# Multi-head cross-attention with output projection, residual addition and layer normalisation

A Trainium2 kernel in raw Bass, and a series of changes to it. Each change is traced through the code, then its result is given.

The kernel runs eight batches of twelve units, where a unit is one group of four heads against one third of the 375 context rows. The tensor engine writes plain scores into `mx_bank` for the row maxima, shifted scores into `st_bank`, and from unit `WIDE` on shifted scores into the four banks of `wide_ring`. The vector engine reduces the maxima in `head_max`, the scalar engine takes the exponentials into `p_tile`, and `values` accumulates the weighted sums in `pv_bank`, except one group of the last batch in `mx_bank[2]`. Projections, transposes and the output product share banks through the lists in `JOBS`, where `claim` waits until the bank's previous job has been read. Hand-written semaphores such as `exp_done`, `max_read`, `pv_done` and `o_raw_ready` order all engines.

## The inputs

The reference program's inputs, by name, type and shape:

~~~text
x: float32 [8, 112, 256]
ctx_1024: float32 [8, 375, 256]
L0_xattn_W_qkv: float32 [768, 256]
L0_xattn_b_qkv: float32 [768]
L0_xattn_W_o: float32 [256, 256]
L0_xattn_b_o: float32 [256]
L0_xattn_ln_gamma: float32 [256]
L0_xattn_ln_beta: float32 [256]
~~~

## The kernel

This version passes the check below. Parts that the changes do not touch are left out, as marked.

~~~python
from contextlib import ExitStack
import numpy as np
import concourse.bass as bass
from concourse import mybir
F32 = mybir.dt.float32
F32R = mybir.dt.float32r
ACT = mybir.ActivationFunctionType
ALU = mybir.AluOpType
AX_X = mybir.AxisListType.X
B, Q, KV, D, H, DK = 8, 112, 375, 256, 16, 16
EPS = 1e-5
PART = 128
EC = D // PART
NC = 3
KC = KV // NC
KVP = KV + 1
NP = H // 2
NG = H // 4
UNITS = NG * NC
GB = 3
VW = DK + 1
SIDES = 2 * DK
KROW = NP * KVP
Q_STACKS = ((0, 1), (1, 3), (3, 6), (6, B))
NQ = len(Q_STACKS)
HP = NP // 2
SPREAD = PART // SIDES
PRODUCTS = ((0, 0), (0, 1), (1, 0))
AHEAD, V_AHEAD = 3, 2
VR = V_AHEAD + 1
PR = 3 * NC
MR = 3
U_OUT, U_OT, U_BIAS, U_Q, U_CONTEXT = 0, 6, 0, 11, 5
U_K = ((9, 11), (8, 10))
U_V = (2, 3, 4)
HALF = UNITS // 2
NORM_WITH = {3: 0, 4: 1, 5: 2, 6: 3, 7: 5}
U_MT = (8, 7, 6, 6, 6, 6, 5)
EARLY_HEADS = 16
EARLY_JOBS = {1: ("Q", 1, 0), 3: ("Q", 1, 1), 5: ("V", 1, 0), 7: ("V", 1, 1), 9: ("MT", 0, 0), 10: ("V", 1, 2),
              13: ("K", 2, 0), 15: ("K", 2, 1)}
FIRST_JOBS = {1: (("MT", 0, 1),), 5: (("Q", 2, 0),), 6: (("Q", 2, 1),)}
S0_JOBS = [("Q", 0, 0), ("K", 1, 0), ("V", 1, 0), ("MT", 0, 0)]
S1_JOBS = [("Q", 0, 1), ("K", 1, 1), ("V", 1, 1)]
M0_JOBS = [("K", 0, 0), ("V", 0, 0), ("Q", 1, 0), ("K", 2, 0), ("V", 2, 0), ("Q", 2, 0), ("K", 3, 0)]
M1_JOBS = [("K", 0, 1), ("V", 0, 1), ("Q", 1, 1), ("K", 2, 1), ("MT", 0, 1), ("V", 2, 1), ("Q", 2, 1), ("MT", 1), ("K", 3, 1)]
for _i in range(1, B - V_AHEAD):
    if _i == 2:
        M1_JOBS.append(("BIAS",))
    if _i >= 3:
        M1_JOBS.append(("OUT", _i - 3))
    M0_JOBS.append(("V", _i + V_AHEAD, 0))
    M1_JOBS.append(("V", _i + V_AHEAD, 1))
    M0_JOBS.append(("MT", _i + 1))
    M1_JOBS.append(("OT", _i - 1))
    if _i + AHEAD < B:
        M0_JOBS.append(("K", _i + AHEAD, 0))
        M1_JOBS.append(("K", _i + AHEAD, 1))
    if _i in (1, 2):
        M0_JOBS.append(("Q", 3, _i - 1))
M0_JOBS += [("OT", 5), ("MT", 7), ("OT", 6), ("OT_LAST", 0), ("OT_LAST", 2)]
M1_JOBS += [("OUT", 3), ("ONT", 4), ("OUT", 4), ("OUT", 5), ("ONT", 6), ("OUT", 6), ("OUT", B - 1)]
X0_JOBS = [("ONT_HALF", 0), ("ONT_HALF", 1)]
X1_JOBS = [("OT_LAST", 1)]
JOBS = (M0_JOBS, M1_JOBS, S0_JOBS, S1_JOBS, X0_JOBS, X1_JOBS)
HEADS = (2, 2, 2, 1, 2, 1, 1, 1, 2, 1, 1, 1)
FIRST_HEADS = ((2, 2, 2, 2, 2, 2, 2, 2, 1, 1, 1, 1), (2, 2, 2, 2, 2, 2, 1, 1, 1, 1, 1, 1))
MAX_HEADS = []
for _n in range(B * UNITS):
    _h = MAX_HEADS[-1].stop if MAX_HEADS else EARLY_HEADS
    _i, _u = divmod(_n, UNITS)
    MAX_HEADS.append(range(_h, min(B * H, _h + (FIRST_HEADS[_i] if _i < len(FIRST_HEADS) else HEADS)[_u])))
assert MAX_HEADS[-1].stop == B * H
def build(nc, x_nat, xT, ctxT, wT, woT, b_cols, bv_cols, b_o, gamma, beta, out):
    ctx = ExitStack()
    with ctx:
        def sb(name, shape, dt=F32):
            return ctx.enter_context(nc.sbuf_tensor(name, shape, dt))
        def sem(name):
            return ctx.enter_context(nc.semaphore(name))
        pw = sb("pw", [PART, PR * 4 * Q])
        w_raw = pw[:, 0:EC * 3 * D].rearrange("p (e n) -> p e n", e=EC)
        p_tile = pw[:, :].rearrange("p (r j q) -> p r j q", r=PR, j=4)
        w_hl = [sb(f"w_hl{s}", [PART, EC, 3 * D], F32R) for s in range(2)]
        wo = sb("wo", [PART, EC, D])
        x_space = sb("x_space", [PART, B * D])
        x_raw = x_space[:, 0:EC * B * Q].rearrange("p (e n) -> p e n", e=EC)
        xb = x_space[0:Q, :].rearrange("q (b d) -> q b d", b=B)
        k_stack = [sb(f"k_stack{i}", [PART, NP, KVP], F32R) for i in range(3)]
        c_raw = [sb(f"c_raw{i}", [PART, EC, KVP]) for i in range(2)]
        c_hl = [sb(f"c_hl{i}", [PART, 2, EC, KVP], F32R) for i in range(2)]
        k_hl = [sb(f"k_hl{i}", [PART, 2, 2, KVP], F32R) for i in range(2)]
        k_full = sb("k_full", [PART, 2, KVP])
# ... lines 94 to 96 left out
        x_hl = (q_stack[3][:, :, :, :, :].rearrange("p s a b q -> p (s a b q)")[:, 0:2 * EC * B * Q]
                .rearrange("p (s e n) -> p s e n", s=2, e=EC))
        v_sb = [sb(f"v_sb{i}", [PART, NC, H, VW]) for i in range(VR)]
        ident = sb("ident", [PART, PART])
        bqk = sb("bqk", [PART, 4])
        bv = sb("bv", [PART, EC])
        bo_rows = sb("bo_rows", [Q, D])
        g_rows = sb("g_rows", [Q, D])
        be_rows = sb("be_rows", [Q, D])
        mx = [sb(f"mx{i}", [Q, 2, NP]) for i in range(2)]
        shift = [sb(f"shift{i}", [2 * NP, 2, Q], F32R) for i in range(2)]
        o_raw = [sb(f"o_raw{i}", [PART, NG * Q]) for i in range(2)]
        bv_rows = o_raw[1][:, 0:EC * Q].rearrange("p (e q) -> p e q", e=EC)
        shift_half = [sb(f"shift_half{t}", [NP, 2, Q], F32R) for t in range(2)]
        rden = sb("rden", [Q, H, 1])
        o_norm = [sb(f"o_norm{i}", [Q, H, DK]) for i in range(2)]
        o_normT = [sb(f"o_normT{i}", [PART, EC, Q]) for i in range(2)]
        z = [sb(f"z{i}", [Q, D]) for i in range(2)]
        stats = sb("stats", [Q, 6])
        mv = [sb(f"mv{i}", [Q, 2]) for i in range(2)]
        var_eps = sb("var_eps", [Q, 1])
        minus_half = sb("minus_half", [Q, 1])
        rstd = sb("rstd", [Q, 1])
        yo = [sb(f"yo{i}", [Q, D]) for i in range(2)]
        def bank(name):
            return ctx.enter_context(nc.psum_tensor(name, [PART, 512], F32))
        st_bank = [bank(f"st_bank{i}") for i in range(2)]
        mx_bank = [bank(f"mx_bank{i}") for i in range(MR)]
        pv_bank = bank("pv_bank")
        m_bank = [bank(f"m_bank{i}") for i in range(2)] + st_bank + mx_bank[0:2]
        bqk_in, bv_in, const_in, xb_in = sem("bqk_in"), sem("bv_in"), sem("const_in"), sem("xb_in")
        w_in = [sem(f"w_in{k}") for k in range(3)]
        x_in = [sem(f"x_in{g}") for g in range(NQ)]
        c_in = [sem(f"c_in{i}") for i in range(2)]
        q_in = [[sem(f"q_in{k}_{side}") for side in range(2)] for k in range(NQ)]
        k_in = [[sem(f"k_in{i}_{t}") for t in range(2)] for i in range(3)]
        shift_in = [sem(f"shift_in{i}") for i in range(2)]
        half_in = [sem(f"half_in{t}") for t in range(2)]
        stored = [sem(f"stored{i}") for i in range(2)]
        w_hi, w_lo, wv_lo, x_hi, x_lo = sem("w_hi"), sem("w_lo"), sem("wv_lo"), sem("x_hi"), sem("x_lo")
        c_hi, c_lo, c_pad = sem("c_hi"), sem("c_lo"), sem("c_pad")
        ident_clear, ident_ready = sem("ident_clear"), sem("ident_ready")
        pv_clear = sem("pv_clear")
        k_ones = [sem(f"k_ones{i}") for i in range(3)]
        q_clear = [sem(f"q_clear{k}") for k in range(NQ)]
        v_ones, bv_ready = sem("v_ones"), sem("bv_ready")
        m_full = [sem(f"m_full{i}") for i in range(len(JOBS))]
        q_hi, q_lo, k_hi, k_lo = sem("q_hi"), sem("q_lo"), sem("k_hi"), sem("k_lo")
        k_taken = sem("k_taken")
        v_ready = sem("v_ready")
        max_full, max_read = sem("max_full"), sem("max_read")
        shift_hi, shift_ready = sem("shift_hi"), sem("shift_ready")
        st_full, exp_done, pv_done = sem("st_full"), sem("exp_done"), sem("pv_done")
        o_raw_ready, rden_ready = sem("o_raw_ready"), sem("rden_ready")
        o_norm_ready, o_normT_ready = sem("o_norm_ready"), sem("o_normT_ready")
        bias_ready, xb_ready = sem("bias_ready"), sem("xb_ready")
        z_ready, stats_ready, mv_ready = sem("z_ready"), sem("stats_ready"), sem("mv_ready")
        half_ready, var_ready = sem("half_ready"), sem("var_ready")
        last_taken = [sem(f"last_taken{k}") for k in range(3)]
        last_norm, half_normT = sem("last_norm"), sem("half_normT")
        last_scaled, last_ready = sem("last_scaled"), sem("last_ready")
        rstd_ready, y_ready, y_scaled, yo_ready = sem("rstd_ready"), sem("y_ready"), sem("y_scaled"), sem("yo_ready")
        W_ORDER = (1, 0, 2)
        WIDE = UNITS * (B - 2) + 4
        wide_ring = mx_bank[0:2] + st_bank
        PV_AT = {WIDE: (B - 2, 0), WIDE + 4: (B - 2, 1), WIDE + 6: (B - 2, 2), WIDE + 8: (B - 2, 3),
                 WIDE + 12: (B - 1, 0), WIDE + 16: (B - 1, 1), WIDE + 18: (B - 1, 2)}
        LAST = (slice(0, 2), slice(2, 3), slice(3, 4))
        def pv_of(b, g):
            return pv_bank if b < B - 1 or g != NG // 2 else mx_bank[2]
        def take_last(copy, k):
            at = slice(LAST[k].start * Q, LAST[k].stop * Q)
            copy(o_raw[(B - 1) % 2][:, at], pv_of(B - 1, LAST[k].start)[:, at]).then_inc(last_taken[k], 1)
        def st_of(n):
            return st_bank[n % 2] if n < WIDE else wide_ring[(n - WIDE) % len(wide_ring)]
        WARM = 4
        def q_stack_of(b):
            return [b0 <= b < b1 for b0, b1 in Q_STACKS].index(True)
        def m_job(*job):
            m = [job in jobs for jobs in JOBS].index(True)
            return m, JOBS[m].index(job)
        last_read = {
            "Q": lambda k, t: (q_lo, 2 * k + t + 1),
            "K": lambda b, t: (k_lo, 2 * b + t + 1) if b < AHEAD else (k_taken, 2 * (b - AHEAD) + t + 1),
            "V": lambda b, n: (v_ready, 2 * b + n + 1),
            "BIAS": lambda: (bias_ready, 1),
            "MT": lambda b, *half: ((o_normT_ready, NORM_WITH[b] + 1) if b in NORM_WITH else
                                    (shift_ready, half[0] + 1 if b == 0 else b + 2)),
            "OT": lambda b: (o_norm_ready, b + 1),
            "ONT": lambda b: (o_normT_ready, b + 1),
            "OUT": lambda b: (z_ready, b + 1),
            "OT_LAST": lambda k: (last_norm, k + 1),
            "ONT_HALF": lambda k: (half_normT, k + 1),
        }
        def wait_full(eng, *job):
            m, n = m_job(*job)
            eng.wait_ge(m_full[m], n + 1)
            return m_bank[m]
        def q_pair(a):
            return 2 * (a % HP) + a // HP
        def q_parts(k):
            return q_first if k == 0 else q_hl
        def q_width(k):
            return (Q_STACKS[k][1] - Q_STACKS[k][0]) * Q
        def q_rows(k):
            return slice(Q_STACKS[k][0] * Q, Q_STACKS[k][1] * Q)
# ... lines 203 to 215 left out
        def stack_shift_half(queue, t, part):
            row = SPREAD * (part + 1) - 1
            to = q_stack[0][row:row + 1, :, :, 0, :].rearrange("p s a q -> p (s a) q")
            queue.dma_start(to[:, t:2 * NP:2, :].bitcast(F32),
                            shift_half[t][:, part, :].bitcast(F32)).then_inc(half_in[t], 16)
        block = ctx.enter_context(nc.Block())
        @block.sync
        def _(sp):
# ... lines 224 to 226 left out
            def load_x(k):
                sp.dma_start(x_raw[:, :, q_rows(k)], xsrc[:, :, q_rows(k)]).then_inc(x_in[k], 16)
            def load_context(b):
                if b >= 2:
                    sp.wait_ge(c_lo, b - 1)
                sp.dma_start(c_raw[b % 2][:, :, 0:KV], csrc[:, :, b, :]).then_inc(c_in[b % 2], 16)
            def load_w(k):
                sp.dma_start(w_raw[:, :, k * D:(k + 1) * D], wsrc[:, :, k * D:(k + 1) * D]).then_inc(w_in[k], 16)
# ... lines 235 to 243 left out
            def stack_k(b, t):
                sp.wait_ge(k_hi, 2 * b + t + 1)
                sp.wait_ge(k_lo, 2 * b + t + 1)
                if b >= 3:
                    sp.wait_ge(st_full, UNITS * (b - 2))
                else:
                    sp.wait_ge(k_ones[b], 1)
                for slot, part in enumerate((0, 1, 0)):
# ... lines 252 to 256 left out
            def store(b):
                if b < B - 1:
                    sp.wait_ge(yo_ready, b + 1)
                else:
                    sp.wait_ge(last_ready, 1)
                sp.dma_start(out[b], yo[b % 2][:, :]).then_inc(stored[b % 2], 16)
# ... lines 263 to 283 left out
            for i in range(B):
# ... lines 285 to 291 left out
                if i in (0, 3):
                    for side in range(2):
                        stack_q(sp, 2 if i == 0 else 3, side)
                if i >= 3:
                    store(i - 3)
# ... lines 297 to 316 left out
            def context_lo(b):
                pool.wait_ge(c_hi, b + 1)
                nc.gpsimd.tensor_tensor(c_hl[b % 2][:, 1, :, :], c_raw[b % 2][:, :, :],
                                        c_hl[b % 2][:, 0, :, :].bitcast(F32), op=ALU.subtract).then_inc(c_lo, 1)
# ... lines 321 to 331 left out
            def clear_q():
                for t in range(2):
                    wait_full(pool, "Q", 3, t)
                for side in range(2):
                    for a in range(NP):
                        last = nc.gpsimd.memset(q_stack[3][:, side, a, :, :].bitcast(F32), 0.0)
                last.then_inc(q_clear[3], 1)
            def subtract_k(b, t):
                pool.wait_ge(k_hi, 2 * b + t + 1)
                nc.gpsimd.tensor_tensor(k_hl[b % 2][:, 1, t, :], k_full[:, t, :], k_hl[b % 2][:, 0, t, :].bitcast(F32),
                                        op=ALU.subtract).then_inc(k_lo, 1)
            def bias_into_x(half):
                pool.wait_ge(bias_ready, 1)
                pool.wait_ge(xb_in, 16)
                for b in range(B // 2 * half, B // 2 * (half + 1)):
                    nc.gpsimd.tensor_tensor(xb[:, b, :], xb[:, b, :], bo_rows[:, :], op=ALU.add).then_inc(xb_ready, 1)
            pool.wait_ge(half_ready, 1)
            def load_rest():
                for tile, source in ((bv, bv_cols), (wo, woT.rearrange("(e p) n -> p e n", p=PART))):
                    pool.dma_start(tile[:], source).then_inc(bv_in, 16)
                for tile, source in ((bo_rows, b_o), (g_rows, gamma), (be_rows, beta)):
                    pool.dma_start(tile[:], source.partition_broadcast(Q)).then_inc(const_in, 16)
                pool.wait_ge(x_lo, NQ)
                pool.dma_start(xb[:, :, :], x_nat.rearrange("b q d -> q b d")).then_inc(xb_in, 16)
# ... lines 356 to 397 left out
        def _(act):
            wsrc = wT.rearrange("(e p) n -> p e n", p=PART)
            def load_w(k):
                act.dma_start(w_raw[:, :, k * D:(k + 1) * D], wsrc[:, :, k * D:(k + 1) * D]).then_inc(w_in[k], 16)
            load_w(1)
            act.dma_start(bqk[:, :], b_cols).then_inc(bqk_in, 16)
            def x_hi_part(k):
                act.wait_ge(x_in[k], 16)
                nc.scalar.copy(x_hl[:, 0, :, q_rows(k)], x_raw[:, :, q_rows(k)]).then_inc(x_hi, 1)
            def w_hi_part(k):
                act.wait_ge(w_in[k], 16)
                nc.scalar.copy(w_hl[0][:, :, k * D:(k + 1) * D], w_raw[:, :, k * D:(k + 1) * D]).then_inc(w_hi, 1)
            def context_hi(b):
                act.wait_ge(c_in[b % 2], 16 * (b // 2 + 1))
                if b < 2:
                    act.wait_ge(c_pad, b + 1)
                else:
                    wait_full(act, "V", b - 2, 1)
                nc.scalar.copy(c_hl[b % 2][:, 0, :, :], c_raw[b % 2][:, :, :]).then_inc(c_hi, 1)
# ... lines 417 to 426 left out
            def k_hi_part(b, t):
                src = wait_full(act, "K", b, t)
                if b >= 2:
                    act.wait_ge(k_in[(b - 2) % 3][t], 48 * ((b - 2) // 3 + 1))
                nc.scalar.activation(k_hl[b % 2][:, 0, t, :], src[:, 0:KVP], ACT.Identity,
                                     bias=bqk[:, 2 + t:3 + t]).then_inc(k_hi, 1)
# ... lines 433 to 441 left out
            def v_part(b, n):
                src = wait_full(act, "V", b, n)
                if b >= VR:
                    act.wait_ge(pv_done, NG * (b - VR + 1))
                else:
                    act.wait_ge(v_ones, b + 1)
                c0, chunks = (0, 2) if n == 0 else (2, 1)
                nc.scalar.copy(v_sb[b % VR][0:KC, c0:c0 + chunks, :, 0:DK],
                               src[0:KC, 0:chunks * D].rearrange("p (c h d) -> p c h d", c=chunks, h=H)
                               ).then_inc(v_ready, 1)
# ... lines 452 to 481 left out
            def take_o(b):
                act.wait_ge(pv_done, NG * (b + 1))
                if b == 1:
                    wait_full(act, "BIAS")
                if b >= 2:
                    m, n = m_job("OT", b - 2)
                    act.wait_ge(m_full[m], n + 1)
                nc.scalar.copy(o_raw[b % 2][:, :], pv_bank[:, 0:NG * Q]).then_inc(o_raw_ready, 1)
            def take_first_half():
                act.wait_ge(pv_done, NG * (B - 1) + LAST[0].stop)
                wait_full(act, "OT", B - 3)
                take_last(nc.scalar.copy, 0)
            def take_half_t(k):
                src = wait_full(act, "ONT_HALF", k)
                nc.scalar.copy(o_normT[(B - 1) % 2][:, k, :], src[:, 0:Q]).then_inc(half_normT, 1)
            def take_o_norm_t(b, *job):
                src = wait_full(act, *job)
                if job[0] == "MT":
                    act.wait_ge(shift_ready, job[1] + 2)
                nc.scalar.copy(o_normT[b % 2][:, :, :],
                               src[:, 0:EC * Q].rearrange("p (k q) -> p k q", k=EC)).then_inc(o_normT_ready, 1)
            for i in range(B):
                for u in range(UNITS):
                    n = UNITS * i + u
                    act.wait_ge(st_full, n + 1)
                    if n >= PR:
                        act.wait_ge(pv_done, (n - PR) // NC + 1)
                    nc.scalar.activation(
                        p_tile[0:KC, n % PR, :, :],
                        st_of(n)[0:KC, 0:4 * Q].rearrange("p (j q) -> p j q", j=4),
                        ACT.Exp, scale=float(DK) ** -0.5).then_inc(exp_done, 1)
                    if u == 1 and i == 0:
                        act.wait_ge(shift_ready, 2)
                        for part in range(2):
                            stack_shift_half(act, 1, part)
                    if u == 1 and i >= 1:
                        take_o(i - 1)
                    if i + V_AHEAD < B and u in U_V[1:]:
                        v_part(i + V_AHEAD, u - U_V[1])
                    if i == 0 and u in (5, 6):
                        q_hi_part(2, u - 5)
                    if i + AHEAD < B and u in U_K[min(i, 1)]:
                        take_k(i + AHEAD, U_K[min(i, 1)].index(u))
                    if u == U_Q and i in (1, 2):
                        q_hi_part(3, i - 1)
                    if u == U_CONTEXT and i + AHEAD + 1 < B:
                        context_hi(i + AHEAD + 1)
                    if i + 1 < B and u == min(U_MT[i] + 1, UNITS - 1):
                        if i + 1 in NORM_WITH:
                            take_o_norm_t(NORM_WITH[i + 1], "MT", i + 1)
                    if u == 3 and i == 6:
                        take_o_norm_t(4, "ONT", 4)
                    if u == 6 and i == B - 1:
                        take_o_norm_t(B - 2, "ONT", B - 2)
                    if u == 9 and i == B - 1:
                        take_first_half()
            act.wait_ge(pv_done, NG * B)
            take_last(nc.scalar.copy, 2)
            take_half_t(0)
            take_half_t(1)
        @block.vector
        def _(dve):
            for i in range(2):
                nc.vector.memset(c_raw[i][:, :, KV:KVP], 0.0).then_inc(c_pad, 1)
            nc.vector.memset(v_sb[0][:, :, :, :], 1.0).then_inc(v_ones, 1)
            nc.vector.memset(pv_bank[:, :], 0.0).then_inc(pv_clear, 1)
            def x_lo_part(k):
                dve.wait_ge(x_hi, k + 1)
                at = q_rows(k)
                nc.vector.tensor_tensor(x_hl[:, 1, :, at], x_raw[:, :, at], x_hl[:, 0, :, at].bitcast(F32),
                                        op=ALU.subtract).then_inc(x_lo, 1)
            def w_lo_part(k):
                dve.wait_ge(w_hi, W_ORDER.index(k) + 1)
                at = slice(k * D, (k + 1) * D)
                nc.vector.tensor_tensor(w_hl[1][:, :, at], w_raw[:, :, at], w_hl[0][:, :, at].bitcast(F32),
                                        op=ALU.subtract).then_inc(w_lo, 1)
            def context_lo(b):
                dve.wait_ge(c_hi, b + 1)
                nc.vector.tensor_tensor(c_hl[b % 2][:, 1, :, :], c_raw[b % 2][:, :, :],
                                        c_hl[b % 2][:, 0, :, :].bitcast(F32), op=ALU.subtract).then_inc(c_lo, 1)
            def q_lo_part(k, t):
# ... lines 563 to 565 left out
                nc.vector.scalar_tensor_tensor(
                    out=q_parts(k)[:, 1, t, 0:n, :],
                    in0=m_bank[m][:, 0:q_width(k)].rearrange("p (b q) -> p b q", b=n),
                    scalar=bqk[:, t:t + 1], in1=q_parts(k)[:, 0, t, 0:n, :].bitcast(F32),
                    op0=ALU.add, op1=ALU.subtract).then_inc(q_lo, 1)
            def k_lo_part(b, t):
                m, _ = m_job("K", b, t)
                dve.wait_ge(k_hi, 2 * b + t + 1)
                nc.vector.scalar_tensor_tensor(
                    out=k_hl[b % 2][:, 1, t, :], in0=m_bank[m][:, 0:KVP], scalar=bqk[:, 2 + t:3 + t],
                    in1=k_hl[b % 2][:, 0, t, :].bitcast(F32), op0=ALU.add, op1=ALU.subtract).then_inc(k_lo, 1)
            def bias_rows():
                src = wait_full(dve, "BIAS")
                dve.wait_ge(const_in, 48)
                nc.vector.tensor_tensor(bo_rows[:, :], src[0:Q, 0:D], bo_rows[:, :], op=ALU.add).then_inc(bias_ready, 1)
# ... lines 581 to 595 left out
            def head_max(n):
                b, h = n // H, n % H
                dve.wait_ge(max_full, n + 1)
                nc.vector.tensor_reduce(mx[b % 2][:, h % 2, q_pair(h // 2):q_pair(h // 2) + 1], mx_bank[n % MR][0:Q, 0:KV],
                                        axis=AX_X, op=ALU.max, negate=True).then_inc(max_read, 1)
            def split_shift(src, to, n):
                nc.vector.tensor_copy(to[:, 0, :], src).then_inc(shift_hi, 1)
                dve.wait_ge(shift_hi, n)
                nc.vector.tensor_tensor(to[:, 1, :], src, to[:, 0, :].bitcast(F32), op=ALU.subtract).then_inc(shift_ready, 1)
            def take_shift_half(t):
                src = wait_full(dve, "MT", 0, t)
                split_shift(src[0:NP, 0:Q], shift_half[t], t + 1)
            def take_shift(b):
                src = wait_full(dve, "MT", b)
                if b >= 3:
                    dve.wait_ge(shift_in[b % 2], 32 * ((b - 1) // 2))
                split_shift(src[0:2 * NP, D:D + Q], shift[b % 2], b + 2)
            def normalise(b):
                src = wait_full(dve, "OT", b)[0:Q, :].rearrange("p (h c) -> p h c", h=H)
                nc.vector.reciprocal(rden[:, :, :], src[:, :, DK:VW]).then_inc(rden_ready, 1)
                dve.wait_ge(rden_ready, b + 1)
                nc.vector.tensor_tensor(o_norm[b % 2][:, :, :], src[:, :, 0:DK],
                                        rden[:, :, :].to_broadcast([Q, H, DK]), op=ALU.mult
                                        ).then_inc(o_norm_ready, 1)
# ... lines 620 to 629 left out
            def take_bv():
                dve.wait_ge(bv_in, 32)
                for e in range(EC):
                    last = nc.vector.tensor_copy(bv_rows[:, e, :], bv[:, e:e + 1].to_broadcast([PART, Q]))
                last.then_inc(bv_ready, 1)
# ... lines 635 to 642 left out
            for i in range(B):
                for u in range(UNITS):
                    heads = MAX_HEADS[UNITS * i + u]
                    for n in heads[:1]:
                        head_max(n)
# ... lines 648 to 659 left out
                    if u == U_OUT + 1 and i >= 3:
                        layer_norm(i - 3 if i < B - 1 else B - 3)
                    if i + 1 < B and u == U_MT[i]:
                        take_shift(i + 1)
# ... lines 664 to 673 left out
                    if u == 8 and i == B - 2:
                        dve.wait_ge(max_read, B * H)
                        nc.vector.memset(mx_bank[2][:, :], 0.0).then_inc(pv_clear, 1)
                    for n in heads[1:]:
                        head_max(n)
            def normalise_last(k):
                g0, n = LAST[k].start, LAST[k].stop - LAST[k].start
                src = wait_full(dve, "OT_LAST", k)[0:Q, 0:n * PART].rearrange("p (h c) -> p h c", h=4 * n)
                at = slice(4 * g0, 4 * (g0 + n))
                nc.vector.reciprocal(rden[:, at, :], src[:, :, DK:VW]).then_inc(rden_ready, 1)
                dve.wait_ge(rden_ready, B + k)
                nc.vector.tensor_tensor(o_norm[(B - 1) % 2][:, at, :], src[:, :, 0:DK],
                                        rden[:, at, :].to_broadcast([Q, 4 * n, DK]), op=ALU.mult
                                        ).then_inc(last_norm, 1)
            dve.wait_ge(pv_done, NG * (B - 1) + LAST[1].stop)
            wait_full(dve, "OT", B - 3)
            take_last(nc.vector.tensor_copy, 1)
# ... lines 691 to 710 left out
        def _(pe):
            def claim(*job):
                m, n = m_job(*job)
                if n >= 1:
                    kind, *at = JOBS[m][n - 1]
                    done, count = last_read[kind](*at)
                    pe.wait_ge(done, count)
                return m_bank[m], m_full[m]
            def project(dst, lhs, rhs, hi, rhs_lo, lhs_lo):
                for k, ((a, c), parts) in enumerate(zip(PRODUCTS, (hi, (rhs_lo,), (lhs_lo,)))):
                    for semaphore, count in parts:
                        pe.wait_ge(semaphore, count)
                    for e in range(EC):
                        last = nc.tensor.matmul(dst, lhs(a, e), rhs(c, e), start=(k + e == 0),
                                                stop=(k == len(PRODUCTS) - 1 and e == EC - 1))
                return last
            def w_split(k):
                return W_ORDER.index(k) + 1
            def q_project(k, t):
                dst, full = claim("Q", k, t)
                project(dst[:, 0:q_width(k)], lambda a, e: w_hl[a][:, e, t * PART:(t + 1) * PART],
                        lambda a, e: x_hl[:, a, e, q_rows(k)],
                        ((x_hi, k + 1), (w_hi, w_split(0))), (x_lo, k + 1), (w_lo, w_split(0))).then_inc(full, 1)
            def k_project(b, t):
                dst, full = claim("K", b, t)
                project(dst[:, 0:KVP], lambda a, e: w_hl[a][:, e, D + t * PART:D + (t + 1) * PART],
                        lambda a, e: c_hl[b % 2][:, a, e, :],
                        ((c_hi, b + 1), (w_hi, w_split(1))), (c_lo, b + 1), (w_lo, w_split(1))).then_inc(full, 1)
            def v_project(b, c):
                if c != 1:
                    claim("V", b, c // 2)
                m, _ = m_job("V", b, c // 2)
                last = project(m_bank[m][0:KC, (c % 2) * D:(c % 2 + 1) * D],
                               lambda a, e: c_hl[b % 2][:, a, e, c * KC:(c + 1) * KC],
                               lambda a, e: w_hl[a][:, e, 2 * D:3 * D],
                               ((c_hi, b + 1), (w_hi, w_split(2))), (wv_lo, 1), (c_lo, b + 1))
                if c != 0:
                    last.then_inc(m_full[m], 1)
            def scores_for_max(n):
                b, h = n // H, n % H
                if h % (H // 2) == 0:
                    pe.wait_ge(k_in[b % 3][h // (H // 2)], 48 * (b // 3 + 1))
                k = q_stack_of(b)
                if h < 2 and b == Q_STACKS[k][0]:
                    pe.wait_ge(q_in[k][h], 48)
                if n >= MR:
                    pe.wait_ge(max_read, n - MR + 1)
                side = h % 2
                nc.tensor.matmul(mx_bank[n % MR][0:Q, 0:KVP],
                                 q_stack[k][:, side, q_pair(h // 2), b - Q_STACKS[k][0], :],
                                 k_stack[b % 3][:, h // 2, :], start=True, stop=True).then_inc(max_full, 1)
            def transpose_max_half(t):
                dst, full = claim("MT", 0, t)
                pe.wait_ge(max_read, H // 2 * (t + 1))
                nc.tensor.transpose(dst[0:NP, 0:Q], mx[0][:, :, :].rearrange("q s a -> q (s a)")[:, t:2 * NP:2],
                                    ident[0:Q, 0:Q]).then_inc(full, 1)
            def transpose_max(b):
                dst, full = claim("MT", b)
                pe.wait_ge(max_read, H * (b + 1))
                if b in NORM_WITH:
                    norm_columns(dst, NORM_WITH[b])
                nc.tensor.transpose(dst[0:2 * NP, D:D + Q], mx[b % 2][:, :, :].rearrange("q s a -> q (s a)"),
                                    ident[0:Q, 0:Q]).then_inc(full, 1)
            def shifted_scores(i, u):
                n, g, c = UNITS * i + u, u // NC, u % NC
                qk = q_stack_of(i)
                if i == 0 and u % HALF == 0:
                    pe.wait_ge(half_in[u // HALF], 32)
                if i >= 1 and u == 0:
                    pe.wait_ge(shift_in[i % 2], 32 * ((i + 1) // 2))
                if n < WIDE:
                    if n >= 2:
                        pe.wait_ge(exp_done, n - 1)
                elif n < WIDE + 2:
                    pe.wait_ge(max_read, B * H)
                else:
                    pe.wait_ge(exp_done, n - len(wide_ring) + 1)
                for k in range(2):
                    last = nc.tensor.matmul(st_of(n)[0:KC, k * 2 * Q:(k + 1) * 2 * Q],
                                            k_stack[i % 3][:, 2 * g + k, c * KC:(c + 1) * KC],
                                            q_stack[qk][:, :, q_pair(2 * g + k), i - Q_STACKS[qk][0], :], start=True, stop=True)
                last.then_inc(st_full, 1)
            def values(b, g, chunks=range(NC)):
                pe.wait_ge(exp_done, UNITS * b + NC * g + chunks[-1] + 1)
                if g == 0 and chunks[0] == 0:
                    pe.wait_ge(v_ready, 2 * b + 2)
                    if b >= 1:
                        pe.wait_ge(o_raw_ready, b)
                if b == B - 1 and g == NG // 2:
                    pe.wait_ge(pv_clear, 2)
                if b == B - 1 and g == NG - 1:
                    pe.wait_ge(last_taken[0], 1)
                for c in chunks:
                    for j in range(4):
                        last = nc.tensor.matmul(pv_of(b, g)[32 * j:32 * j + VW, g * Q:(g + 1) * Q],
                                                v_sb[b % VR][0:KC, c, 4 * g + j, :],
                                                p_tile[0:KC, (UNITS * b + NC * g + c) % PR, j, :],
                                                start=(c == 0), stop=(c == NC - 1))
                if chunks[-1] == NC - 1:
                    last.then_inc(pv_done, 1)
            def transpose_o(b):
                dst, full = claim("OT", b)
                pe.wait_ge(o_raw_ready, b + 1)
                for g in range(NG):
                    last = nc.tensor.transpose(dst[0:Q, g * PART:(g + 1) * PART],
                                               o_raw[b % 2][:, g * Q:(g + 1) * Q], ident[:, :])
                last.then_inc(full, 1)
# ... lines 818 to 824 left out
            def transpose_o_norm(b):
                dst, full = claim("ONT", b)
                norm_columns(dst, b).then_inc(full, 1)
            def out_project(b):
                dst, full = claim("OUT", b)
                pe.wait_ge(o_normT_ready, b + 1)
                for k in range(EC):
                    last = nc.tensor.matmul(dst[0:Q, D:2 * D], o_normT[b % 2][:, k, :], wo[:, k, :],
                                            start=(k == 0), stop=(k == EC - 1))
                last.then_inc(full, 1)
            def transpose_last(k):
                dst, full = claim("OT_LAST", k)
                pe.wait_ge(last_taken[k], 1)
                if k == 1:
                    pe.wait_ge(exp_done, UNITS * B - 2)
                for g in range(LAST[k].start, LAST[k].stop):
                    at = (g - LAST[k].start) * PART
                    last = nc.tensor.transpose(dst[0:Q, at:at + PART], o_raw[(B - 1) % 2][:, g * Q:(g + 1) * Q],
                                               ident[:, :])
                last.then_inc(full, 1)
            def residual():
                dst, _ = claim("OUT", B - 1)
                pe.wait_ge(xb_ready, B)
                nc.tensor.matmul(dst[0:Q, D:2 * D], ident[0:Q, 0:Q], xb[:, B - 1, :], start=True, stop=False)
            def transpose_norm_half(k):
                dst, full = claim("ONT_HALF", k)
                pe.wait_ge(last_norm, (1, 3)[k])
                pe.wait_ge(exp_done, UNITS * B - 3)
                flat = o_norm[(B - 1) % 2][:, :, :].rearrange("q h d -> q (h d)")
                nc.tensor.transpose(dst[:, 0:Q], flat[:, k * PART:(k + 1) * PART], ident[0:Q, 0:Q]).then_inc(full, 1)
            def out_half(k):
                pe.wait_ge(half_normT, k + 1)
                m, _ = m_job("OUT", B - 1)
                last = nc.tensor.matmul(m_bank[m][0:Q, D:2 * D], o_normT[(B - 1) % 2][:, k, :], wo[:, k, :],
                                        start=False, stop=(k == 1))
                if k == 1:
                    last.then_inc(m_full[m], 1)
# ... lines 862 to 866 left out
                                            stop=(e == EC - 1))
                last.then_inc(full, 1)
            pe.wait_ge(v_ones, 1)
            flat = v_sb[0][:, :, :, :].rearrange("p c h d -> p (c h d)")
            for _ in range(WARM):
                nc.tensor.matmul(mx_bank[0][:, 0:256], flat[:, 0:PART], flat[:, 0:256], start=True, stop=True)
            for t in range(2):
                k_project(0, t)
            for t in range(2):
                q_project(0, t)
            for c in range(NC):
                v_project(0, c)
            for t in range(2):
                k_project(1, t)
            projects = {"K": k_project, "Q": q_project, "V": v_project, "MT": lambda b, t: transpose_max_half(t)}
            for n in range(EARLY_HEADS):
                scores_for_max(n)
                if n in EARLY_JOBS:
                    kind, *at = EARLY_JOBS[n]
                    if n == 9:
                        pe.wait_ge(ident_ready, 1)
                    projects[kind](*at)
            pe.wait_ge(v_ready, 4)
            pe.wait_ge(pv_clear, 1)
            for i in range(B):
                for u in range(UNITS):
                    n = UNITS * i + u
                    heads = MAX_HEADS[n]
                    if n < WIDE:
                        shifted_scores(i, u)
                    elif u % 2 == 0:
                        for v in (u, u + 1):
                            shifted_scores(i, v)
                    if u == UNITS - 2 and i == B - 1:
                        residual()
                    for h in heads[:1]:
                        scores_for_max(h)
                    if n >= WIDE:
                        if n in PV_AT:
                            values(*PV_AT[n])
                    elif u % HALF == 1 and n > 2:
                        for group in (n // NC - 2, n // NC - 1):
                            values(*divmod(group, NG))
                    if i == 0:
                        for kind, *at in FIRST_JOBS.get(u, ()):
                            projects[kind](*at)
                    if u == U_BIAS and i == 2:
                        bias_of_values()
                    if u == U_OUT and i >= 3:
                        out_project(i - 3 if i < B - 1 else B - 3)
                    if u == 2 and i == 6:
                        transpose_o_norm(4)
                    if u == 3 and i == 6:
                        transpose_o(5)
                    if u == 5 and i == 6:
                        out_project(4)
                    if i + 1 < B and u == U_MT[i]:
                        transpose_max(i + 1)
                    if u == U_OT and 1 <= i <= 5:
                        transpose_o(i - 1)
                    if u == 4 and i == B - 1:
                        transpose_o(B - 2)
                    if u == 6 and i == B - 1:
                        transpose_o_norm(B - 2)
                    if u == 8 and i == B - 1:
                        out_project(B - 2)
                    if u == UNITS - 2 and i == B - 1:
                        transpose_last(0)
                    if i + V_AHEAD < B and u in U_V:
                        v_project(i + V_AHEAD, U_V.index(u))
                    if i + AHEAD < B and u in U_K[min(i, 1)]:
                        k_project(i + AHEAD, U_K[min(i, 1)].index(u))
                    if u == U_Q and i in (1, 2):
                        q_project(3, i - 1)
                    for h in heads[1:]:
                        scores_for_max(h)
            values(B - 1, NG - 1, range(NC - 1))
            transpose_last(1)
            values(B - 1, NG - 1, range(NC - 1, NC))
            transpose_norm_half(0)
            transpose_last(2)
            out_half(0)
            transpose_norm_half(1)
            out_half(1)
def by_stack(a):
    rest = a.shape[1:]
    return a.reshape(2, 4, 2, DK, *rest).transpose(0, 2, 3, 1, *range(4, 4 + len(rest))).reshape(D, *rest)
def kernel(x, ctx_1024, L0_xattn_W_qkv, L0_xattn_b_qkv, L0_xattn_W_o, L0_xattn_b_o, L0_xattn_ln_gamma,
           L0_xattn_ln_beta):
    import concourse.bacc as bacc
    from concourse.bass_utils import run_bass_kernel_spmd
    x, ctx_1024, w, b, w_o = (np.asarray(a) for a in (x, ctx_1024, L0_xattn_W_qkv, L0_xattn_b_qkv, L0_xattn_W_o))
    w_rows = np.concatenate([by_stack(w[0:D]), by_stack(w[D:2 * D]), w[2 * D:]])
    b_qk = np.concatenate([by_stack(b[0:D]), by_stack(b[D:2 * D])])
    arrays = {
# ... lines 962 to 974 left out
    args = [nc.dram_tensor(name, a.shape, mybir.dt.from_np(a.dtype), kind="ExternalInput").ap()
            for name, a in arrays.items()]
    out = nc.dram_tensor("out", (B, Q, D), F32, kind="ExternalOutput").ap()
# ... lines 978 to 980 left out
~~~

## The check

Each version is built for the chip and then run in the instruction-level simulator with its race detector on. The run must end, and the outputs must be finite and agree with the reference within bounds. A version can fail by a data race (a PSUM bank conflict among them), a semaphore race, a deadlock, NaN or inf, wrong values, a read of memory that it has not written, or a refusal by the build. The simulator fills memory that was never written with NaN and refuses most reads of bytes that still belong to an earlier tile.

## Change 1, to the kernel above

~~~diff
--- before.py
+++ after.py
@@ -778,10 +778,10 @@
                     pe.wait_ge(half_in[u // HALF], 32)
                 if i >= 1 and u == 0:
                     pe.wait_ge(shift_in[i % 2], 32 * ((i + 1) // 2))
-                if n < WIDE:
+                if n < WIDE + 2:
                     if n >= 2:
                         pe.wait_ge(exp_done, n - 1)
-                elif n < WIDE + 2:
+                elif n < WIDE + len(wide_ring):
                     pe.wait_ge(max_read, B * H)
                 else:
                     pe.wait_ge(exp_done, n - len(wide_ring) + 1)
~~~

The change alters the waits in `shifted_scores`: units `WIDE` and `WIDE + 1` now wait on `exp_done`, and units `WIDE + 2` and `WIDE + 3` on `max_read`. Two things are to be checked: whether `head_max` has finished reading `mx_bank[0]` and `mx_bank[1]` before units `WIDE` and `WIDE + 1` overwrite them, and whether the exponentials have read `st_bank` before units `WIDE + 2` and `WIDE + 3` do.

`wide_ring` is `mx_bank[0:2] + st_bank` and `WIDE` is 76, so unit 76 writes `mx_bank[0]` and unit 77 writes `mx_bank[1]`. `MAX_HEADS` reaches 122 heads before batch 6 and gives heads 126 and 127 to unit 74. `mx_bank[n % MR]` puts them in the same two banks, where `head_max` on the vector engine reads them. Units 76 and 77 now wait for `exp_done` 75 and 76, which count exponentials. The last `max_read` wait before them, in `scores_for_max(127)`, is 127 - 3 + 1 = 125 and covers heads 0 to 124. `transpose_max(7)`, which waits for 128, is issued at `u == 5`, after the pair. Unit 76 can therefore write `mx_bank[0]` while `head_max(126)` reads it.

Units 78 and 79 write `st_bank[0]` and `st_bank[1]`, last read by exponentials 74 and 75. Unit 77 has already waited for `exp_done` 76 on the same queue, so that place holds. The first does not: the Trainium skill, "PSUM — Partial Sum Buffer", states that two engines on one bank and quadrant at once collide without arbitration.

Verdict: it fails with a data race.

Result: the version failed with a data race.

~~~text
PsumBankConflict: PSUM bank conflict (core 0): PE WRITE(mx_bank0) and the earlier DVE READ(mx_bank0) both use PSUM bank 2, partitions 0-31, and nothing orders them: the earlier instruction is DVE instruction #194 and engine PE is only synchronized with DVE instructions through #190. Two engines may not access one 2048-byte PSUM bank within the same 32-partition quadrant at the same time, reads included and whether or not their bytes overlap (here partitions 0-111 on DVE and 0-124 on PE): the bank is one single-ported RAM per partition and the hardware does not arbitrate. On trn2 the NEFF runs to completion and NRT reports TRAINIUM_NC_ERROR_TYPE_PSUM_COLLISION (NRT_EXEC_COMPLETED_WITH_ERR, code 1004), a colliding read can return corrupted data and a colliding Activation or DVE write is mostly dropped; measured for every pairing of a PE write, an Activation read or write and a DVE read or write in one block, clean across quadrants and across banks. Order the two with a semaphore wait, or put them on different banks. (neuron-cc's scheduler fences such pairs, in a pass concourse does not run; Tile serializes the accesses to each PSUM bank.)
[cut]
~~~

## Change 2, to the kernel above

~~~diff
--- before.py
+++ after.py
@@ -60,9 +60,9 @@
         M0_JOBS.append(("Q", 3, _i - 1))
 M0_JOBS += [("OT", 5), ("MT", 7), ("OT", 6), ("OT_LAST", 0), ("OT_LAST", 2)]
 M1_JOBS += [("OUT", 3), ("ONT", 4), ("OUT", 4), ("OUT", 5), ("ONT", 6), ("OUT", 6), ("OUT", B - 1)]
-X0_JOBS = [("ONT_HALF", 0), ("ONT_HALF", 1)]
-X1_JOBS = [("OT_LAST", 1)]
-JOBS = (M0_JOBS, M1_JOBS, S0_JOBS, S1_JOBS, X0_JOBS, X1_JOBS)
+S0_JOBS += [("ONT_HALF", 0), ("ONT_HALF", 1)]
+S1_JOBS.append(("OT_LAST", 1))
+JOBS = (M0_JOBS, M1_JOBS, S0_JOBS, S1_JOBS)
 HEADS = (2, 2, 2, 1, 2, 1, 1, 1, 2, 1, 1, 1)
 FIRST_HEADS = ((2, 2, 2, 2, 2, 2, 2, 2, 1, 1, 1, 1), (2, 2, 2, 2, 2, 2, 1, 1, 1, 1, 1, 1))
 MAX_HEADS = []
@@ -123,7 +123,7 @@
         st_bank = [bank(f"st_bank{i}") for i in range(2)]
         mx_bank = [bank(f"mx_bank{i}") for i in range(MR)]
         pv_bank = bank("pv_bank")
-        m_bank = [bank(f"m_bank{i}") for i in range(2)] + st_bank + mx_bank[0:2]
+        m_bank = [bank(f"m_bank{i}") for i in range(2)] + st_bank
         bqk_in, bv_in, const_in, xb_in = sem("bqk_in"), sem("bv_in"), sem("const_in"), sem("xb_in")
         w_in = [sem(f"w_in{k}") for k in range(3)]
         x_in = [sem(f"x_in{g}") for g in range(NQ)]
@@ -158,9 +158,9 @@
         rstd_ready, y_ready, y_scaled, yo_ready = sem("rstd_ready"), sem("y_ready"), sem("y_scaled"), sem("yo_ready")
         W_ORDER = (1, 0, 2)
         WIDE = UNITS * (B - 2) + 4
-        wide_ring = mx_bank[0:2] + st_bank
-        PV_AT = {WIDE: (B - 2, 0), WIDE + 4: (B - 2, 1), WIDE + 6: (B - 2, 2), WIDE + 8: (B - 2, 3),
-                 WIDE + 12: (B - 1, 0), WIDE + 16: (B - 1, 1), WIDE + 18: (B - 1, 2)}
+        LATE = WIDE + 2
+        SINGLE = UNITS * (B - 1) + NC
+        wide_ring = st_bank + mx_bank[0:2]
         LAST = (slice(0, 2), slice(2, 3), slice(3, 4))
         def pv_of(b, g):
             return pv_bank if b < B - 1 or g != NG // 2 else mx_bank[2]
@@ -514,7 +514,7 @@
                         act.wait_ge(shift_ready, 2)
                         for part in range(2):
                             stack_shift_half(act, 1, part)
-                    if u == 1 and i >= 1:
+                    if u == (1 if i < B - 1 else 2) and i >= 1:
                         take_o(i - 1)
                     if i + V_AHEAD < B and u in U_V[1:]:
                         v_part(i + V_AHEAD, u - U_V[1])
@@ -778,10 +778,10 @@
                     pe.wait_ge(half_in[u // HALF], 32)
                 if i >= 1 and u == 0:
                     pe.wait_ge(shift_in[i % 2], 32 * ((i + 1) // 2))
-                if n < WIDE:
+                if n < WIDE + 2:
                     if n >= 2:
                         pe.wait_ge(exp_done, n - 1)
-                elif n < WIDE + 2:
+                elif n < WIDE + len(wide_ring):
                     pe.wait_ge(max_read, B * H)
                 else:
                     pe.wait_ge(exp_done, n - len(wide_ring) + 1)
@@ -892,19 +892,16 @@
                 for u in range(UNITS):
                     n = UNITS * i + u
                     heads = MAX_HEADS[n]
-                    if n < WIDE:
-                        shifted_scores(i, u)
-                    elif u % 2 == 0:
-                        for v in (u, u + 1):
-                            shifted_scores(i, v)
-                    if u == UNITS - 2 and i == B - 1:
+                    shifted_scores(i, u)
+                    if u == UNITS - 1 and i == B - 1:
                         residual()
                     for h in heads[:1]:
                         scores_for_max(h)
-                    if n >= WIDE:
-                        if n in PV_AT:
-                            values(*PV_AT[n])
-                    elif u % HALF == 1 and n > 2:
+                    if i == B - 1 and u in (5, 8, 11):
+                        values(i, u // NC - 1)
+                    elif n >= SINGLE and u % NC == 1 + (n > LATE) and not (i == B - 1 and u > 2):
+                        values(*divmod(n // NC - 1, NG))
+                    elif n < SINGLE and u % HALF == 1 and n > 2:
                         for group in (n // NC - 2, n // NC - 1):
                             values(*divmod(group, NG))
                     if i == 0:
@@ -930,7 +927,7 @@
                         transpose_o_norm(B - 2)
                     if u == 8 and i == B - 1:
                         out_project(B - 2)
-                    if u == UNITS - 2 and i == B - 1:
+                    if u == UNITS - 1 and i == B - 1:
                         transpose_last(0)
                     if i + V_AHEAD < B and u in U_V:
                         v_project(i + V_AHEAD, U_V.index(u))
~~~

The change puts `st_bank` first in `wide_ring`, moves the `ONT_HALF` and `OT_LAST` 1 transposes onto `st_bank`, issues scores one unit at a time and reschedules `values`, `take_o` and `residual`. Two things are to be checked: whether the waits on `pv_done`, `exp_done` and `o_raw_ready` form no cycle in the last two batches, and whether the exponentials have read `st_bank` before `transpose_last(1)` and `transpose_norm_half` write it.

Exponential n waits for `pv_done` (n - 9) // 3 + 1, so it needs groups through (n - 9) // 3. Group G needs exponential 3G + 2, and scores n from 80 on need exponential n - 4. The branch `n >= SINGLE` (87) never runs, since `u > 2` there. Groups 24 and 25 are issued in unit 79, 26 and 27 in 85, then 28, 29 and 30 in 89, 92 and 95. Their last exponentials 77, 83, 86, 89 and 92 need groups 22, 24, 25, 26 and 27, all issued in earlier units. Scores 85, 88, 91 and 94 need groups 24 to 27, issued by then. `take_o(6)` follows exponential 86 and needs group 27 from unit 85; `values(7, 0)` waits for it in unit 89. `take_first_half` follows exponential 93 and needs group 29 from unit 92. None of these waits points forward.

With `st_bank` first in the ring, units 92 and 93 are its last users; 94 and 95 use `mx_bank`. `transpose_last(1)` writes `st_bank[1]` after `exp_done` 94, which includes exponential 93. `transpose_norm_half` writes `st_bank[0]` after 93, which includes exponential 92. Units 76 and 77 follow exponentials 74 and 75, and units 78 and 79 follow `max_read` 128.

Verdict: it passes the check.

Result: the version passed the check.

## Change 3, to the kernel above

~~~diff
--- before.py
+++ after.py
@@ -892,12 +892,8 @@
                 for u in range(UNITS):
                     n = UNITS * i + u
                     heads = MAX_HEADS[n]
-                    if n < WIDE:
-                        shifted_scores(i, u)
-                    elif u % 2 == 0:
-                        for v in (u, u + 1):
-                            shifted_scores(i, v)
-                    if u == UNITS - 2 and i == B - 1:
+                    shifted_scores(i, u)
+                    if u == UNITS - 1 and i == B - 1:
                         residual()
                     for h in heads[:1]:
                         scores_for_max(h)
~~~

The change issues `shifted_scores` one unit at a time from `WIDE` on, instead of in pairs, and moves `residual` to the last unit. Two things are to be checked: whether each `values` call in `PV_AT` waits only for exponentials whose scores the tensor queue has already issued, and whether `residual` still opens its sum in `m_bank[1]` after `OUT` of `B - 2` is read and before `out_half(0)`.

`values` waits for `exp_done` 12b + 3g + 3, so the entries of `PV_AT` at units 76, 80, 82, 84, 88, 92 and 94 need exponentials through 74, 77, 80, 83, 86, 89 and 92. Each is below its unit's number, and `shifted_scores(i, u)` opens every unit, so those scores are already issued. The exponentials need value groups through (n - 9) // 3: 21, 22, 23, 24, 25, 26 and 27. Groups through 23 are issued by unit 73, and 24 to 27 in units 76, 80, 82 and 84, each ahead of its need. `values(7, 0)` also waits for `take_o(6)`, behind exponential 85, and `transpose_last(0)` in unit 94 for `take_first_half`, behind exponential 93; the scores of both are issued by then. Units 76 and 77 keep their wait for `max_read` 128.

`("OUT", B - 1)` follows `("OUT", 6)` in `M1_JOBS`, so `claim` inside `residual` waits for `z_ready` 7, and `out_project(6)` is issued in unit 92. `residual` now runs in unit 95 with `start=True`; `out_half(0)` comes after the loop with `start=False`. The Trainium skill, "TensorE: Matmul & The Clock Gate", states that matmuls start and complete in program order, so the sum is opened first. `transpose_last(0)`, now ahead of it, writes `m_bank[0]`.

Verdict: it passes the check.

Result: the version passed the check.

## Change 4, on top of change 2

~~~diff
--- before.py
+++ after.py
@@ -778,10 +778,10 @@
                     pe.wait_ge(half_in[u // HALF], 32)
                 if i >= 1 and u == 0:
                     pe.wait_ge(shift_in[i % 2], 32 * ((i + 1) // 2))
-                if n < WIDE + 2:
+                if n < WIDE:
                     if n >= 2:
                         pe.wait_ge(exp_done, n - 1)
-                elif n < WIDE + len(wide_ring):
+                elif n < WIDE + 2:
                     pe.wait_ge(max_read, B * H)
                 else:
                     pe.wait_ge(exp_done, n - len(wide_ring) + 1)
~~~

The change makes units `WIDE` and `WIDE + 1` wait on `max_read` in place of `exp_done`, and the two units after them on `exp_done` in place of `max_read`. Two things are to be checked: whether `mx_bank[0:2]` has been read by `head_max` before units `WIDE + 2` and `WIDE + 3` write it, and whether `st_bank` has been read by the exponentials before units `WIDE` and `WIDE + 1` do.

`wide_ring` is `st_bank + mx_bank[0:2]` in the version it starts from, so units 76 and 77 write `st_bank[0]` and `st_bank[1]`, and units 78 and 79 write `mx_bank[0]` and `mx_bank[1]`. Units 76 and 77 now wait for `max_read` 128, which is every `head_max`. Units 78 and 79 stand behind them on the tensor queue, so `mx_bank[0:2]` has been read although their own waits are `exp_done` 75 and 76.

Below `WIDE`, `st_of` returns `st_bank[n % 2]`, so exponential 74 reads `st_bank[0]` and exponential 75 reads `st_bank[1]`. The last `exp_done` wait before unit 76 is unit 75's, for 74, which covers exponentials 0 to 73. `transpose_o(5)` waits for `o_raw_ready` 6, which `take_o(5)` raises after exponential 73 and before exponential 74. `max_read` counts vector reductions and orders no exponential. The matmul of unit 76 can thus write 125 partitions of `st_bank[0]` while exponential 74 reads them. Unit 77 has the same gap against exponential 75, one unit later. The scalar engine and the tensor engine race on the bank.

Verdict: it fails with a data race.

Result: the version failed with a data race.

~~~text
PsumBankConflict: PSUM bank conflict (core 0): PE WRITE(st_bank0) and the earlier Activation READ(st_bank0) both use PSUM bank 0, partitions 0-31, and nothing orders them: the earlier instruction is Activation instruction #155 and engine PE is only synchronized with Activation instructions through #154. Two engines may not access one 2048-byte PSUM bank within the same 32-partition quadrant at the same time, reads included and whether or not their bytes overlap (here partitions 0-124 on Activation and 0-124 on PE): the bank is one single-ported RAM per partition and the hardware does not arbitrate. On trn2 the NEFF runs to completion and NRT reports TRAINIUM_NC_ERROR_TYPE_PSUM_COLLISION (NRT_EXEC_COMPLETED_WITH_ERR, code 1004), a colliding read can return corrupted data and a colliding Activation or DVE write is mostly dropped; measured for every pairing of a PE write, an Activation read or write and a DVE read or write in one block, clean across quadrants and across banks. Order the two with a semaphore wait, or put them on different banks. (neuron-cc's scheduler fences such pairs, in a pass concourse does not run; Tile serializes the accesses to each PSUM bank.)
[cut]
~~~

## Change 5, to the kernel above

~~~diff
--- before.py
+++ after.py
@@ -60,9 +60,9 @@
         M0_JOBS.append(("Q", 3, _i - 1))
 M0_JOBS += [("OT", 5), ("MT", 7), ("OT", 6), ("OT_LAST", 0), ("OT_LAST", 2)]
 M1_JOBS += [("OUT", 3), ("ONT", 4), ("OUT", 4), ("OUT", 5), ("ONT", 6), ("OUT", 6), ("OUT", B - 1)]
-X0_JOBS = [("ONT_HALF", 0), ("ONT_HALF", 1)]
-X1_JOBS = [("OT_LAST", 1)]
-JOBS = (M0_JOBS, M1_JOBS, S0_JOBS, S1_JOBS, X0_JOBS, X1_JOBS)
+S0_JOBS += [("ONT_HALF", 0), ("ONT_HALF", 1)]
+S1_JOBS.append(("OT_LAST", 1))
+JOBS = (M0_JOBS, M1_JOBS, S0_JOBS, S1_JOBS)
 HEADS = (2, 2, 2, 1, 2, 1, 1, 1, 2, 1, 1, 1)
 FIRST_HEADS = ((2, 2, 2, 2, 2, 2, 2, 2, 1, 1, 1, 1), (2, 2, 2, 2, 2, 2, 1, 1, 1, 1, 1, 1))
 MAX_HEADS = []
~~~

The change appends the `ONT_HALF` and `OT_LAST` 1 jobs to `S0_JOBS` and `S1_JOBS`, so they use `st_bank` instead of `mx_bank[0:2]`, and leaves `wide_ring` as printed. Two things are to be checked: whether the last exponential on `st_bank[0]` is done before `transpose_norm_half(0)` writes that bank, and whether the last exponential on `st_bank[1]` is done before `transpose_last(1)` writes that one.

`JOBS` now has four lists, so `m_job` puts `ONT_HALF` in `m_bank[2]`, which is `st_bank[0]`, and `OT_LAST` 1 in `m_bank[3]`, which is `st_bank[1]`. `wide_ring` is `mx_bank[0:2] + st_bank`, so the last units there are 94 on `st_bank[0]` and 95 on `st_bank[1]`. `transpose_norm_half(0)` itself waits for `exp_done` 93, but the two closing `values` calls ahead of it on the tensor queue wait for 95 and 96. Exponential 94 is therefore done, and `st_bank[0]` is free.

`transpose_last(1)` stands between those two calls. Its own `exp_done` wait is `UNITS * B - 2`, 94, and the call before it, `values(B - 1, NG - 1, range(NC - 1))`, waited for 95, which covers exponentials 0 to 94. Exponential 95, which reads `st_bank[1]`, makes the count 96, and that is awaited only by the next call. `last_taken[1]` follows `pv_done` 31 on the vector engine, whose groups end with exponential 92. The transpose can write `st_bank[1]` while the scalar engine reads it, a collision that the Trainium skill, "PSUM — Partial Sum Buffer", says the hardware does not arbitrate.

Verdict: it fails with a data race.

Result: the version failed with a data race.

~~~text
PsumBankConflict: PSUM bank conflict (core 0): PE WRITE(st_bank1) and the earlier Activation READ(st_bank1) both use PSUM bank 1, partitions 0-31, and nothing orders them: the earlier instruction is Activation instruction #181 and engine PE is only synchronized with Activation instructions through #180. Two engines may not access one 2048-byte PSUM bank within the same 32-partition quadrant at the same time, reads included and whether or not their bytes overlap (here partitions 0-124 on Activation and 0-111 on PE): the bank is one single-ported RAM per partition and the hardware does not arbitrate. On trn2 the NEFF runs to completion and NRT reports TRAINIUM_NC_ERROR_TYPE_PSUM_COLLISION (NRT_EXEC_COMPLETED_WITH_ERR, code 1004), a colliding read can return corrupted data and a colliding Activation or DVE write is mostly dropped; measured for every pairing of a PE write, an Activation read or write and a DVE read or write in one block, clean across quadrants and across banks. Order the two with a semaphore wait, or put them on different banks. (neuron-cc's scheduler fences such pairs, in a pass concourse does not run; Tile serializes the accesses to each PSUM bank.)
[cut]
~~~
